# A change to a kernel

A Trainium2 kernel in Tile. Each change is traced through the code before it is run; then its result is given, and at the end why.

## The inputs

The reference program's inputs, by name, type and shape:

~~~text
x: float32 [8, 384, 32, 32]
L0_conv_norm_w: float32 [384]
L0_conv_in_proj_w: float32 [768, 384]
L0_conv_conv1d_w: float32 [384, 4]
L0_conv_conv1d_b: float32 [384]
L0_conv_x_proj_w: float32 [56, 384]
L0_conv_dt_proj_w: float32 [384, 24]
L0_conv_dt_proj_b: float32 [384]
L0_conv_A_log: float32 [384, 16]
L0_conv_D_param: float32 [384]
L0_conv_out_proj_w: float32 [384, 384]
L0_conv_scale_mod: float32 [1]
L0_conv_dw_w: float32 [384, 3, 3]
L0_conv_dw_b: float32 [384]
L0_conv_res_scale: float32 [1]
L1_attn_Wq: float32 [384, 64]
L1_attn_Wk: float32 [384, 64]
L1_attn_Wv: float32 [384, 384]
L1_ffn_c_fc_1: float32 [1536, 32]
L1_ffn_c_fc_2: float32 [1, 12]
L1_ffn_c_proj_1: float32 [32, 1536]
L1_ffn_c_proj_2: float32 [12, 1]
~~~

## The kernel

This version passes the check below.

~~~python
import math
from contextlib import ExitStack
import concourse.bass as bass
import concourse.tile as tile
from concourse import mybir
from concourse._compat import with_exitstack
from concourse.masks import make_causal_mask, make_identity
F32 = mybir.dt.float32
AF = mybir.ActivationFunctionType
ALU = mybir.AluOpType
AX = mybir.AxisListType
P = 128
HB = 512
STEPS = [(1, 1), (1, 0), (0, 0), (0, 1)]
POOL_C = (1, 4, 7)
TMP, SIDE = 5, 5
RUSH = 3.0
START, LATER = -40.0, -8.0
class _Op:
    __slots__ = (
        "eng", "call", "args", "kw", "due", "rush", "seq", "cost", "tail", "bytes", "table", "batch", "tiles", "rank",
        "succ", "left", "ready",
    )
class _Engine:
    def __init__(self, plan, name, real):
        self._plan, self._name, self._real = plan, name, real
    def __getattr__(self, method):
        def record(*args, **kw):
            self._plan.add(self._name, getattr(self._real, method), method, args, kw)
        return record
class Plan:
    SETS = {
        AF.Exp: "natural_log_exp_and_others", AF.Ln: "natural_log_exp_and_others",
        AF.Silu: "silu_and_others", AF.Tanh: "silu_and_others", AF.Gelu: "gelu_and_others",
    }
    SWITCH = 1.3
    SPARE = 99
    HURRY = 16.0
    PATIENCE = 3.0
    HOP = 0.15
    RATE = 260e3
    AHEAD = 9.0
    FAR = 1 << 24
    def __init__(self, nc, tc):
        self.nc, self.tc = nc, tc
        self.ops = []
        self.due = 0.0
        self.rush = 0.0
        self.slots = {}
        self.tags = [None]
        self.batch = None
        self.tensor = _Engine(self, "tensor", nc.tensor)
        self.vector = _Engine(self, "vector", nc.vector)
        self.scalar = _Engine(self, "scalar", nc.scalar)
        self.gpsimd = _Engine(self, "gpsimd", nc.gpsimd)
        self.sync = _Engine(self, "sync", nc.sync)
    def tile(self, pool, shape, tag, bufs=1):
        if tag not in self.slots:
            self.slots[tag] = [
                pool.tile(shape, F32, tag=f"{tag}{i}", name=f"{tag}_{i}") for i in range(bufs)
            ]
        like = self.slots[tag][0]
        pattern, size = [], 1
        for n in reversed(shape[1:]):
            pattern.insert(0, (size, n))
            size *= n
        pattern.insert(0, (like.ap[0][0], shape[0]))
        self.tags.append(tag)
        return bass.AP(like.tensor, like.offset + (len(self.tags) - 1) * self.FAR, pattern)
    def _bind(self, t):
        if not isinstance(t, bass.AP) or t.offset < self.FAR:
            return t
        tile, off = divmod(t.offset, self.FAR)
        return bass.AP(self.slots[self.tags[tile]][self.slot[tile]].tensor, off, t.ap)
    def add(self, eng, call, method, args, kw):
        op = _Op()
        op.eng, op.call, op.args, op.kw = eng, call, args, kw
        op.due, op.rush, op.seq = self.due, self.rush, len(self.ops)
        outs = [args[0]] + [v for k, v in kw.items() if k == "accum_out"]
        ins = [v for v in args[1:] if isinstance(v, bass.AP)]
        ins += [v for k, v in kw.items() if k != "accum_out" and isinstance(v, bass.AP)]
        op.tiles = [(t, True) for t in outs] + [(t, False) for t in ins]
        n = max(math.prod(t.shape[1:]) for t in (outs[0], ins[0]) if len(t.shape) > 1) if ins else 1
        op.tail, op.bytes = self.HOP, 0
        op.table, op.batch = None, self.batch
        if method == "dma_start":
            op.bytes = math.prod(outs[0].shape) * 4
            op.cost = 0.45 if eng == "sync" else 1.0
        elif eng == "tensor":
            once = kw.get("is_transpose") or method == "transpose"
            narrow = outs[0].shape[0] <= 32
            op.cost = (1.3 if once else 0.95 if narrow else 2.0) * max(n, 64) / 1e3
            op.tail += 0.2
        elif eng == "vector":
            scan = method == "tensor_tensor_scan"
            op.cost = 0.14 + (2.09 if scan else 1.04) * n / 1e3
            if method in ("tensor_copy", "bn_aggr"):
                op.cost = 0.16
        elif eng == "scalar":
            aps = sum(1 for k, v in kw.items() if k in ("scale", "bias") and isinstance(v, bass.AP))
            op.cost = 0.21 + 0.714 * n / 1e3 + 0.05 * aps + 0.2 * ("accum_out" in kw)
            if method == "activation":
                op.table = self.SETS.get(args[2])
        elif eng == "gpsimd":
            op.cost = (0.45 + 1.0 * n / 1e3) if len(ins) == 1 else (0.1 + 2.3 * n / 1e3)
        self.ops.append(op)
    def spread(self, gen, a, e):
        marks = [len(self.ops)]
        for _ in gen:
            marks.append(len(self.ops))
        if marks[-1] < len(self.ops):
            marks.append(len(self.ops))
        k = len(marks) - 1
        for i in range(k):
            for op in self.ops[marks[i] : marks[i + 1]]:
                op.due = a + (e - a) * i / k
    def _span(self, t):
        dims = list(t.ap)
        tile, off = divmod(t.offset, self.FAR)
        if t.space != bass.MemoryType.DRAM:
            off %= dims[0][0]
            dims = dims[1:]
        lo = off + sum(min(0, s * (c - 1)) for s, c in dims)
        hi = off + sum(max(0, s * (c - 1)) for s, c in dims) + 1
        return tile, lo, hi
    def _link(self):
        self.ops.sort(key=lambda op: (op.due, op.seq))
        seen, users = {}, {}
        for op in self.ops:
            op.succ, op.left, op.ready = [], 0, 0.0
        for i, op in enumerate(self.ops):
            op.seq = i
            rush = op.rush
            preds = set()
            mine = set()
            for t, write in op.tiles:
                name, lo, hi = self._span(t)
                if not name:
                    continue
                if name not in seen:
                    seen[name] = ([], [])
                    users[name] = 0
                elif self.tags[name] == "w":
                    rush = max(rush, self.HURRY)
                mine.add(name)
                writes, reads = seen[name]
                if t.space == bass.MemoryType.PSUM:
                    lo, hi, write = lo // HB * HB, -(-hi // HB) * HB, True
                preds.update(o for l, h, o in writes if l < hi and lo < h)
                if write:
                    preds.update(o for l, h, o in reads if l < hi and lo < h)
                    writes[:] = [w for w in writes if w[0] < lo or w[1] > hi]
                    reads[:] = [r for r in reads if r[0] < lo or r[1] > hi]
                    writes.append((lo, hi, op))
                else:
                    reads.append((lo, hi, op))
            op.rank = (op.due - rush, i)
            op.tiles = mine
            for name in mine:
                users[name] += 1
            preds.discard(op)
            op.left = len(preds)
            for o in preds:
                o.succ.append(op)
        return users
    def order(self):
        users = self._link()
        tag_of, last = self.tags, {}
        free = {tag: [(0.0, i) for i in range(len(ts))] for tag, ts in self.slots.items()}
        queue = {tag: [] for tag in self.slots}
        for name in users:
            queue[tag_of[name]].append(name)
        self.slot = {}
        engines = ("tensor", "vector", "scalar", "gpsimd", "sync")
        clock = dict.fromkeys(engines, 0.0)
        cand = {e: [op for op in self.ops if op.eng == e and not op.left] for e in engines}
        table, kept = None, 0.0
        drained = 0.0
        batches = {}
        for op in self.ops:
            if op.batch is not None and op.table is not None:
                batches[op.batch] = batches.get(op.batch, 0) + 1
        batch = None
        started = []
        total = len(self.ops)
        def at(op):
            t = op.ready
            for name in op.tiles:
                if name in self.slot:
                    continue
                tag = tag_of[name]
                if not free[tag] or (queue[tag][0] != name and len(free[tag]) < self.SPARE):
                    return None
                t = max(t, min(free[tag])[0])
            if op.table not in (None, table) and batches.get(batch):
                t = max(t, kept + self.PATIENCE)
            return t
        while len(started) < total:
            best = None
            for e in engines:
                ts = [(at(op), op) for op in cand[e]]
                ts = [(t, op) for t, op in ts if t is not None]
                if not ts:
                    continue
                now = max(clock[e], min(t for t, _ in ts))
                if best is None or now < best[0]:
                    best = (now, e, ts)
            assert best, "no instruction can start"
            now, e, ts = best
            op = min((op for t, op in ts if t <= now), key=lambda op: op.rank)
            cand[e].remove(op)
            for name in op.tiles:
                if name in self.slot:
                    continue
                tag = tag_of[name]
                self.slot[name] = min(free[tag])[1]
                free[tag].remove(min(free[tag]))
                queue[tag].remove(name)
            cost = op.cost
            if op.table is not None and op.table != table:
                cost += self.SWITCH
                table = op.table
            started.append((now, op))
            end = clock[e] = now + cost
            done = end + op.tail
            if op.bytes:
                drained = max(drained, end + 0.3) + op.bytes / self.RATE
                done = drained + 1.6
                clock[e] = max(end, drained - self.AHEAD)
            if op.table is not None:
                kept, batch = end, op.batch
                if batch is not None:
                    batches[batch] -= 1
            for name in op.tiles:
                users[name] -= 1
                last[name] = max(last.get(name, 0.0), done)
                if not users[name]:
                    free[tag_of[name]].append((last[name], self.slot[name]))
            for o in op.succ:
                o.left -= 1
                o.ready = max(o.ready, end if o.eng == e and not op.bytes else done)
                if not o.left:
                    cand[o.eng].append(o)
        self.started = started
        return [op for _, op in started]
    def issue(self):
        table = None
        with self.tc.manual_schedule():
            for op in self.order():
                if op.table is not None and op.table != table:
                    table = op.table
                    self.nc.scalar.preload_act_table_set(table)
                args = [self._bind(v) for v in op.args]
                op.call(*args, **{k: self._bind(v) for k, v in op.kw.items()})
@with_exitstack
def conv_attn_kernel(
    ctx: ExitStack,
    tc: tile.TileContext,
    x: bass.AP,
    in_wT: bass.AP,
    out_wT: bass.AP,
    xp_wT: bass.AP,
    dt_wT: bass.AP,
    conv1d_w: bass.AP,
    dw_w: bass.AP,
    a_log: bass.AP,
    vecs: bass.AP,
    row: bass.AP,
    wq: bass.AP,
    wk: bass.AP,
    wv: bass.AP,
    fc1: bass.AP,
    cp1T: bass.AP,
    rope: bass.AP,
    out: bass.AP,
):
    nc = tc.nc
    NB, C, H, W = x.shape
    L = H * W
    NC = C // P
    NS = a_log.shape[1]
    R = dt_wT.shape[0]
    NX = xp_wT.shape[1]
    NJ = cp1T.shape[1]
    NI = C // NJ
    NF = cp1T.shape[0] // P
    NG = P // NJ
    CG = 16
    NE = P // CG
    SG = NS // NE
    NQ = 4
    NU = C // (NQ * CG)
    NT = HB // P
    HR = HB // W
    const = ctx.enter_context(tc.tile_pool(name="const", bufs=1))
    l0 = ctx.enter_context(tc.tile_pool(name="l0", bufs=1))
    l1 = ctx.enter_context(tc.tile_pool(name="l1", bufs=1))
    dram = ctx.enter_context(tc.tile_pool(name="dram", bufs=1, space=bass.MemoryType.DRAM))
    ps_y = ctx.enter_context(tc.tile_pool(name="ps_y", bufs=1, space=bass.MemoryType.PSUM))
    ps_b = ctx.enter_context(tc.tile_pool(name="ps_b", bufs=1, space=bass.MemoryType.PSUM))
    ps_w = ctx.enter_context(tc.tile_pool(name="ps_w", bufs=1, space=bass.MemoryType.PSUM))
    rota = ["w"]
    def bank():
        rota.append(rota.pop(0))
        if rota[-1] == "w":
            return plan.tile(ps_w, [P, HB], "w", 2)
        return plan.tile(ps_b, [P, HB], rota[-1])
    xv = x.rearrange("b (cc p) h w -> b p cc (h w)", p=P)
    ov = out.rearrange("b (cc p) h w -> b cc p (h w)", p=P)
    plan = Plan(nc, tc)
    ident = const.tile([P, P], F32, name="ident")
    make_identity(nc, ident)
    ones = const.tile([P, P], F32, name="ones")
    nc.vector.memset(ones, 1.0)
    eps = const.tile([P, 2], F32, name="eps")
    nc.vector.memset(eps[:, 0:1], 1e-6)
    nc.vector.memset(eps[:, 1:2], 1e-5)
    cmask = const.tile([P, P], F32, name="cmask")
    make_causal_mask(nc, cmask, -1e30)
    def weight(shape, nm):
        return plan.tile(const, shape, nm)
    def load(src, shape, nm, eng=plan.sync):
        t = weight(shape, nm)
        eng.dma_start(t, src)
        return t
    plan.due = START
    vec = load(vecs, [P, 5, NC], "vec")
    v_norm, v_cb, v_dtb, v_d, v_dwb = (vec[:, i] for i in range(5))
    plan.due = START + 0.2
    win = load(in_wT[:, :C].rearrange("(cc p) e -> p cc e", p=P), [P, NC, C], "win")
    cw = load(conv1d_w.rearrange("(cc p) k -> p cc k", p=P), [P, NC, 4], "cw")
    xp = load(xp_wT.rearrange("(cc p) e -> p cc e", p=P), [P, NC, NX], "xp")
    dtw = load(dt_wT, [R, C], "dtw")
    xps = weight([P, NC, NX], "xps")
    plan.vector.tensor_copy(xps[:, :, :R], xp[:, :, :R])
    for w in range(2):
        cols = slice(R + w * NS, R + (w + 1) * NS)
        for cc in range(NC):
            plan.vector.tensor_copy(
                xps[:, cc, cols].rearrange("p (n g) -> p n g", g=SG),
                xp[:, cc, cols].rearrange("p (g n) -> p n g", g=SG),
            )
    nega = weight([P, C // CG, SG], "nega")
    logs = a_log.rearrange("(j c q) n -> j q c n", c=CG, q=NQ)
    for j in range(C // CG // NQ):
        for q in range(NQ):
            for g in range(SG):
                plan.gpsimd.dma_start(
                    nega[:, j * NQ + q, g : g + 1], logs[j, q, :, g * NE : (g + 1) * NE]
                )
    negf = nega.rearrange("p j g -> p (j g)")
    plan.scalar.activation(negf, negf, AF.Exp)
    plan.vector.tensor_scalar_mul(negf, negf, -1.0)
    ddiag = weight([P, NC, P], "ddiag")
    turn = "p (r q) -> p q r"
    for cc in range(NC):
        plan.gpsimd.tensor_scalar(
            ddiag[:, cc].rearrange("p (q r) -> p q r", q=NQ), ident.rearrange(turn, q=NQ),
            v_d[:, cc : cc + 1], None, ALU.mult,
        )
    held = weight([P, CG], "held")
    plan.vector.reduce_sum(held, ident.rearrange("p (c n) -> p c n", n=NE), axis=AX.X)
    sel = weight([P, 2, 2 * CG], "sel")
    plan.vector.memset(sel, 0.0)
    for i in range(2):
        plan.vector.tensor_copy(sel[:, i, i * CG : (i + 1) * CG], held)
    plan.due = LATER
    row_sb = load(row.to_broadcast([P, row.shape[1]]), [P, row.shape[1]], "row_sb")
    rs = row_sb[:, 1:2]
    c2 = row_sb[:, 2 : 2 + NI]
    cp2 = row_sb[:, 2 + NI : 2 + 2 * NI]
    gs = weight([P, 2], "gs")
    plan.vector.tensor_mul(gs[:, 0:1], row_sb[:, 0:1], rs)
    plan.vector.tensor_scalar_mul(gs[:, 1:2], rs, 0.5)
    gsc, hrs = gs[:, 0:1], gs[:, 1:2]
    dww = load(dw_w.rearrange("(cc p) kh kw -> p cc (kh kw)", p=P), [P, NC, 9], "dww")
    raw = plan.tile(l0, [P, NQ, HB], "hs", 5).rearrange("p q t -> p (q t)")[:, : NC * C]
    raw = raw.rearrange("p (cc e) -> p cc e", cc=NC)
    plan.sync.dma_start(raw, in_wT[:, C:].rearrange("(cc p) e -> p cc e", p=P))
    wz = weight([P, NC, C], "wz")
    for cc in range(NC):
        for m in range(NC):
            cols = slice(m * P, (m + 1) * P)
            plan.gpsimd.tensor_copy(
                wz[:, cc, cols].rearrange("p (q r) -> p q r", q=NQ),
                raw[:, cc, cols].rearrange(turn, q=NQ),
            )
    wout = weight([P, NC, C], "wout")
    for cc in range(NC):
        plan.sync.dma_start(
            wout[:, cc], out_wT[cc * P : (cc + 1) * P].rearrange("(r q) e -> q r e", q=NQ)
        )
    wvs = load(wv.rearrange("(cc p) e -> p cc e", p=P), [P, NC, C], "wvs")
    fc1s = load(fc1, [P, NF // NG, P], "fc1s")
    cp1s = load(cp1T.rearrange("(fc p) j -> p fc j", p=P), [P, NF, NJ], "cp1s")
    qk = []
    K = wq.shape[1]
    for nm, w in (("wqs", wq), ("wks", wk)):
        t = weight([P, NC, 2 * K], nm)
        plan.sync.dma_start(t[:, :, :K], w.rearrange("(cc p) k -> p cc k", p=P))
        pairs = t.rearrange("p cc (r i two) -> p cc r i two", r=2, two=2)
        for cc in range(NC):
            plan.vector.tensor_scalar_mul(pairs[:, cc, 1, :, 0], pairs[:, cc, 0, :, 1], -1.0)
            plan.vector.tensor_copy(pairs[:, cc, 1, :, 1], pairs[:, cc, 0, :, 0])
        qk.append(t)
    wqs, wks = qk
    sscale = 1.0 / K**0.5
    fold = weight([P, P], "fold")
    for i in range(2):
        plan.vector.tensor_add(fold[:, i * K : (i + 1) * K], ident[:, :K], ident[:, K:])
    every = weight([P, NJ], "every")
    plan.vector.tensor_add(every, ident[:, :NJ], ident[:, NJ : 2 * NJ])
    for g in range(2, NG):
        plan.vector.tensor_add(every, every, ident[:, g * NJ : (g + 1) * NJ])
    emat = weight([P, NJ, NI], "emat")
    plan.vector.tensor_mul(
        emat,
        every.unsqueeze(2).to_broadcast([P, NJ, NI]),
        cp2.unsqueeze(1).to_broadcast([P, NJ, NI]),
    )
    emat = emat.rearrange("p j i -> p (j i)")
    carry = weight([P, NU * SG, NQ], "carry")
    xn_t, u_t, z_t = {}, {}, {}
    def tmp():
        return plan.tile(l0, [P, HB], "tmp", TMP)
    def load_x(b, h):
        xt = [tmp() for _ in range(NC)]
        for cc in range(NC):
            plan.sync.dma_start(xt[cc], xv[b, :, cc, h * HB : (h + 1) * HB])
        return xt
    def norm_in(b, h):
        xt = load_x(b, h)
        yield
        if b not in xn_t:
            xn_t[b] = plan.tile(l0, [P, NC, L], "xn")
            u_t[b] = plan.tile(l0, [P, NC, L], "u")
        xn, u = xn_t[b], u_t[b]
        cols = slice(h * HB, (h + 1) * HB)
        ms = bank()
        for cc in range(NC):
            plan.scalar.square(xn[:, cc, cols], xt[cc])
            plan.tensor.matmul(ms, ones, xn[:, cc, cols], start=cc == 0, stop=cc == NC - 1)
        plan.scalar.activation(ms, ms, AF.Ln, bias=eps[:, 0:1], scale=1.0 / C)
        plan.scalar.activation(ms, ms, AF.Exp, scale=-0.5)
        for cc in range(NC):
            plan.vector.scalar_tensor_tensor(
                xn[:, cc, cols], xt[cc], v_norm[:, cc : cc + 1], ms, ALU.mult, ALU.mult
            )
        yield
        for m in range(NC):
            pu = bank()
            for cc in range(NC):
                plan.tensor.matmul(
                    pu, win[:, cc, m * P : (m + 1) * P], xn[:, cc, cols],
                    start=cc == 0, stop=cc == NC - 1,
                )
            plan.scalar.copy(u[:, m, cols], pu)
            yield
    sg_t = {}
    def conv(b, h):
        xn = xn_t[b]
        for cc in range(NC):
            img = xn[:, cc].rearrange("p (h w) -> p h w", w=W)
            cols = slice(h * HB, (h + 1) * HB)
            pc = bank()
            sv = pc.rearrange("p (h w) -> p h w", w=W)
            plan.scalar.activation(
                pc, xn[:, cc, cols], AF.Identity,
                bias=v_dwb[:, cc : cc + 1], scale=dww[:, cc, 4:5],
            )
            for k in (0, 1, 2, 3, 5, 6, 7, 8):
                dy, dx = k // 3 - 1, k % 3 - 1
                r0, r1 = max(h * HR, -dy), min((h + 1) * HR, H - dy)
                c0, c1 = max(0, -dx), min(W, W - dx)
                o = sv[:, r0 - h * HR : r1 - h * HR, c0:c1]
                plan.vector.scalar_tensor_tensor(
                    o, img[:, r0 + dy : r1 + dy, c0 + dx : c1 + dx],
                    dww[:, cc, k : k + 1], o, ALU.mult, ALU.add,
                )
            sg = sg_t[b, h, cc] = tmp()
            plan.scalar.copy(sg, pc)
            yield
    lx_t, zs_t = {}, {}
    def local(b, h):
        cols = slice(h * HB, (h + 1) * HB)
        lx = lx_t[b, h] = plan.tile(dram, [C, HB], "lx", 4)
        for cc in range(NC):
            xt = tmp()
            plan.sync.dma_start(xt, xv[b, :, cc, cols])
            sg = sg_t[b, h, cc]
            plan.scalar.activation(sg, sg, AF.Identity, bias=hrs, scale=hrs)
            plan.gpsimd.tensor_mul(sg, sg, xn_t[b][:, cc, cols])
            plan.gpsimd.tensor_add(xt, xt, sg)
            plan.sync.dma_start(lx[cc * P : (cc + 1) * P], xt)
            yield
    def gate(b, h):
        z = z_t[b, h] = plan.tile(l0, [P, NC, HB], "uc", 2)
        for m in range(NC):
            pz = bank()
            for cc in range(NC):
                plan.tensor.matmul(
                    pz, wz[:, cc, m * P : (m + 1) * P],
                    xn_t[b][:, cc, h * HB : (h + 1) * HB],
                    start=cc == 0, stop=cc == NC - 1,
                )
            plan.scalar.copy(z[:, m], pz)
            yield
    def keep_gate(b, h):
        zs = zs_t[b, h] = plan.tile(dram, [P, NC, HB], "zs", 4)
        plan.sync.dma_start(zs, z_t[b, h])
    uc_t, prep_t = {}, {}
    def conv_tokens(b, si):
        d, h = STEPS[si]
        t0 = h * HB
        u = u_t[b]
        uc = uc_t[b, si] = plan.tile(l0, [P, NC, HB], "uc", 2)
        for cc in range(NC):
            pc = bank()
            plan.scalar.activation(
                pc, u[:, cc, t0 : t0 + HB], AF.Identity,
                bias=v_cb[:, cc : cc + 1], scale=cw[:, cc, 3:4],
            )
            for k in (2, 1, 0):
                s = k - 3 if d == 0 else 3 - k
                a, e = max(t0, -s), min(t0 + HB, L - s)
                o = pc[:, a - t0 : e - t0]
                plan.vector.scalar_tensor_tensor(
                    o, u[:, cc, a + s : e + s], cw[:, cc, k : k + 1], o, ALU.mult, ALU.add
                )
            plan.scalar.copy(uc[:, cc], pc)
            yield
    def prepare(b, si):
        uc = uc_t[b, si]
        ud = plan.tile(dram, [C, HB], "ud", 8)
        for cc in range(NC):
            plan.sync.dma_start(ud[cc * P : (cc + 1) * P], uc[:, cc])
        px = bank()
        for cc in range(NC):
            plan.tensor.matmul(px[:NX], xps[:, cc], uc[:, cc], start=cc == 0, stop=cc == NC - 1)
        xd = plan.tile(l0, [NX, HB], "xd")
        plan.scalar.copy(xd, px[:NX])
        bd = plan.tile(dram, [2 * NS, HB], "bd", 8)
        plan.sync.dma_start(bd, xd[R:])
        yield
        kept = [plan.tile(dram, [NC * 2 * CG, NQ * HB], nm, 8) for nm in ("dd", "db")]
        for cc in range(NC):
            pd = bank()
            plan.tensor.matmul(pd, dtw[:, cc * P : (cc + 1) * P], xd[:R], start=True, stop=True)
            sp, dl = tmp(), tmp()
            bias = v_dtb[:, cc : cc + 1]
            plan.scalar.activation(sp, pd, AF.Abs, bias=bias)
            plan.scalar.activation(dl, pd, AF.Relu, bias=bias)
            plan.scalar.activation(sp, sp, AF.Exp, scale=-1.0)
            plan.scalar.activation(sp, sp, AF.Ln, bias=ones[:, 0:1])
            plan.gpsimd.tensor_add(dl, dl, sp)
            plan.gpsimd.tensor_mul(uc[:, cc], uc[:, cc], dl)
            for kd, t in zip(kept, (dl, uc[:, cc])):
                rows = kd[cc * 2 * CG : (cc + 1) * 2 * CG]
                plan.sync.dma_start(rows.rearrange("r (q t) -> (r q) t", q=NQ), t)
            yield
        prep_t[b, si] = (ud, bd, *kept)
    y_t = {}
    def side():
        return plan.tile(l0, [P, HB], "side", SIDE)
    def scan(b, si):
        d, h = STEPS[si]
        ud, bd, dd, db = prep_t[b, si]
        save, restore = si in (0, 2), si in (1, 3)
        n_u = NU * SG
        t0 = (4 * b + si) * n_u
        spread = {}
        for w, nm, bufs, due in ((0, "br", 2, t0 - 4.0), (1, "cr", 1, t0 - 1.5)):
            plan.due = due
            spread[nm] = plan.tile(l0, [P, SG, HB], nm, bufs)
            rows = bd[w * NS : (w + 1) * NS].rearrange("(n g) t -> n (g t)", g=SG)
            plan.sync.dma_start(
                spread[nm].rearrange("p g t -> p (g t)"),
                rows.unsqueeze(0).to_broadcast([CG, NE, SG * HB]),
            )
        br, cr = spread["br"], spread["cr"]
        cb = []
        for g in range(SG):
            plan.due = t0 + g - 0.3
            cb.append(plan.tile(ps_b, [P, HB], "cb", SG))
            plan.scalar.copy(cb[g], cr[:, g])
        for k in range(n_u):
            q, g = divmod(k, SG)
            cc, part = divmod(q, 2)
            t = t0 + k
            if g == 0:
                rows = slice(q * CG, (q + 1) * CG)
                wide = [CG, NE, NQ * HB]
                plan.due = t - 3.6
                du = plan.tile(l0, [P, NQ, HB], "hs", 5)
                plan.sync.dma_start(
                    du.rearrange("p q t -> p (q t)"), db[rows].unsqueeze(1).to_broadcast(wide)
                )
                plan.due = t - 3.4
                dl = []
                for i in range(0, NQ, 2):
                    dl.append(plan.tile(l0, [P, 2, HB], "dl", 3))
                    plan.sync.dma_start(
                        dl[-1].rearrange("p q t -> p (q t)"),
                        dd[rows, i * HB : (i + 2) * HB].unsqueeze(1).to_broadcast([CG, NE, 2 * HB]),
                    )
                if part == 0:
                    plan.due = t - 2.0
                    ut = side()
                    plan.sync.dma_start(ut, ud[cc * P : (cc + 1) * P])
                    if si >= 2:
                        y0 = side()
                        plan.sync.dma_start(y0, y_t[b, h, cc])
                    plan.due, plan.rush = t + 0.5, RUSH
                    y = plan.tile(ps_y, [P, HB], "y")
                    plan.tensor.matmul(y, ddiag[:, cc], ut, start=True, stop=False,
                                       skip_group_check=True)
                    if si >= 2:
                        plan.tensor.matmul(y, ident, y0, start=False, stop=False,
                                           skip_group_check=True)
                    plan.rush = 0.0
            plan.due = t - 1.5
            hs = du if g == SG - 1 else plan.tile(l0, [P, NQ, HB], "hs", 5)
            plan.gpsimd.tensor_mul(hs, du, br[:, g].unsqueeze(1).to_broadcast([P, NQ, HB]))
            for i in range(NQ):
                j = (2 * cc + part) * NQ + i
                plan.due = t + (-0.8, -0.6, -0.4, 0.01)[i]
                da = plan.tile(ps_b, [P, HB], "da", 3)
                plan.scalar.activation(da, dl[i // 2][:, i % 2], AF.Exp, scale=nega[:, j, g : g + 1])
                plan.due = t + 0.18 * i
                o, a = hs[:, i], da
                if d:
                    o, a = o[:, ::-1], a[:, ::-1]
                init = carry[:, k, i : i + 1] if restore else 0.0
                plan.vector.tensor_tensor_scan(o, a, o, init, ALU.mult, ALU.add)
            if save:
                plan.due, plan.rush = t + 0.6, RUSH
                plan.scalar.copy(carry[:, k], hs[:, :, 0 if d else HB - 1])
                plan.rush = 0.0
            plan.due = t + 0.7
            if k in POOL_C:
                plan.gpsimd.tensor_mul(hs, hs, cr[:, g].unsqueeze(1).to_broadcast([P, NQ, HB]))
            else:
                plan.vector.tensor_mul(hs, hs, cb[g].unsqueeze(1).to_broadcast([P, NQ, HB]))
            plan.due, plan.rush = t + 1.2, RUSH
            done = part == 1 and g == SG - 1
            for i in range(NQ):
                plan.tensor.matmul(
                    y[i * 2 * CG : (i + 1) * 2 * CG], sel[:, part], hs[:, i],
                    start=False, stop=done, skip_group_check=True,
                )
            plan.rush = 0.0
            if done:
                if si < 2:
                    plan.due, plan.rush = t + 1.25, RUSH
                    ys = side()
                    plan.scalar.copy(ys, y)
                    plan.rush = 0.0
                    y_t[b, h, cc] = plan.tile(dram, [P, HB], "yd", 8)
                    plan.sync.dma_start(y_t[b, h, cc], ys)
                else:
                    plan.due = t - 1.0
                    if cc == 0:
                        yz_t[b, h] = []
                    yz = side()
                    yz_t[b, h].append(yz)
                    plan.sync.dma_start(yz, zs_t[b, h][:, cc])
                    plan.due, plan.rush = t + 1.25, RUSH
                    plan.vector.scalar_tensor_tensor(yz, y, gsc, yz, ALU.mult, ALU.mult)
                    plan.rush = 0.0
    yz_t = {}
    def project(b, h, t1):
        yz = yz_t[b, h]
        lx = []
        for cc in range(NC):
            lx.append(tmp())
            plan.sync.dma_start(lx[cc], lx_t[b, h][cc * P : (cc + 1) * P])
        yield
        for i in range(NT):
            cols = slice(i * P, (i + 1) * P)
            po = bank()
            for cc in range(NC):
                plan.tensor.matmul(
                    po[:, :C], yz[cc][:, cols], wout[:, cc], start=cc == 0, stop=False,
                    skip_group_check=True,
                )
            for cc in range(NC):
                plan.tensor.matmul(
                    po[:, cc * P : (cc + 1) * P], lx[cc][:, cols], ident,
                    start=False, stop=cc == NC - 1, is_transpose=True, skip_group_check=True,
                )
            plan.scalar.copy(t1[:, h * NT + i], po[:, :C])
            yield
    def token_norm(t1, ti0):
        mv = plan.tile(l1, [P, NT, 2], "mv")
        for i in range(NT):
            st = plan.tile(l1, [P, nc.vector.BN_STATS_DIM], "st", 2)
            plan.vector.bn_stats(st, t1[:, ti0 + i])
            plan.vector.bn_aggr(mv[:, i], st)
        nrm = plan.tile(l1, [P, 2, NT], "nrm", 2)
        plan.scalar.activation(nrm[:, 0], mv[:, :, 1], AF.Ln, bias=eps[:, 1:2])
        plan.scalar.activation(nrm[:, 0], nrm[:, 0], AF.Exp, scale=-0.5)
        plan.gpsimd.tensor_scalar_mul(nrm[:, 1], mv[:, :, 0], -1.0)
        plan.gpsimd.tensor_mul(nrm[:, 1], nrm[:, 1], nrm[:, 0])
        return nrm
    def normed(t1, ti0, nrm, i):
        xt = plan.tile(l1, [P, C], "xt", 2)
        plan.scalar.activation(
            xt, t1[:, ti0 + i], AF.Identity,
            scale=nrm[:, 0, i : i + 1], bias=nrm[:, 1, i : i + 1],
        )
        return xt
    kv_t = {}
    def attention(b, hh, t1):
        if b not in kv_t:
            kv_t[b] = (
                plan.tile(l1, [P, L], "k"),
                plan.tile(l1, [P, L // P, C], "v"),
            )
        k_all, v_all = kv_t[b]
        half = slice(hh * HB, (hh + 1) * HB)
        nrm = token_norm(t1, hh * NT)
        yield
        xT = plan.tile(l1, [P, NG, HB], "gl")[:, :NC]
        for i in range(NT):
            xt = normed(t1, hh * NT, nrm, i)
            pt = bank()
            for cc in range(NC):
                plan.tensor.transpose(
                    pt[:, cc * P : (cc + 1) * P], xt[:, cc * P : (cc + 1) * P], ident
                )
            plan.scalar.copy(
                xT[:, :, i * P : (i + 1) * P],
                pt[:, :C].rearrange("p (cc t) -> p cc t", cc=NC),
            )
            yield
        cs = tmp()
        plan.sync.dma_start(cs, rope[:, half])
        def turned(w, nm):
            dst = plan.tile(l1, [P, HB], "q")
            pq = bank()
            for cc in range(NC):
                plan.tensor.matmul(pq, w[:, cc], xT[:, cc], start=cc == 0, stop=cc == NC - 1)
            plan.vector.tensor_mul(dst, pq, cs)
            return dst
        kp = turned(wks, "kp")
        yield
        pk = bank()
        plan.tensor.matmul(pk, fold, kp, start=True, stop=True)
        plan.scalar.copy(k_all[:, half], pk)
        yield
        q = turned(wqs, "q")
        yield
        for i in range(NT):
            pv = bank()
            for cc in range(NC):
                plan.tensor.matmul(
                    pv[:, :C], xT[:, cc, i * P : (i + 1) * P], wvs[:, cc],
                    start=cc == 0, stop=cc == NC - 1,
                )
            plan.scalar.copy(v_all[:, hh * NT + i], pv[:, :C])
            yield
        for i in range(NT):
            ti = hh * NT + i
            spans = [(s, min(s + HB, (ti + 1) * P)) for s in range(0, (ti + 1) * P, HB)]
            ng = len(spans)
            sm = plan.tile(l1, [P, 8], "sm", 2)
            scores = []
            for g, (s0, s1) in enumerate(spans):
                pg = bank()
                diag = g == ng - 1
                plan.tensor.matmul(
                    pg[:, : s1 - s0], q[:, i * P : (i + 1) * P], k_all[:, s0:s1],
                    start=True, stop=not diag,
                )
                if diag:
                    plan.tensor.matmul(
                        pg[:, s1 - s0 - P : s1 - s0], ident, cmask, start=False, stop=True
                    )
                plan.vector.reduce_max(sm[:, g : g + 1], pg[:, : s1 - s0], axis=AX.X)
                scores.append(pg)
            if ng == 2:
                plan.vector.reduce_max(sm[:, 3:4], sm[:, 0:2], axis=AX.X)
            top = sm[:, 3:4] if ng == 2 else sm[:, 0:1]
            plan.vector.tensor_scalar_mul(sm[:, 2:3], top, -sscale)
            pr = plan.tile(l1, [P, L], "p", 2)
            for g, (s0, s1) in enumerate(spans):
                plan.scalar.activation(
                    pr[:, s0:s1], scores[g][:, : s1 - s0], AF.Exp,
                    bias=sm[:, 2:3], scale=sscale, accum_out=sm[:, 4 + g : 5 + g],
                )
            yield
            total = sm[:, 4:5]
            if ng == 2:
                total = sm[:, 7:8]
                plan.vector.reduce_sum(total, sm[:, 4:6], axis=AX.X)
            plan.vector.reciprocal(sm[:, 6:7], total)
            pT = plan.tile(l1, [P, L], "p", 2)
            for s0, s1 in spans:
                pg = bank()
                for s in range(s0, s1, P):
                    plan.tensor.transpose(pg[:, s - s0 : s - s0 + P], pr[:, s : s + P], ident)
                plan.scalar.copy(pT[:, s0:s1], pg[:, : s1 - s0])
            yield
            pa = bank()
            for j in range(ti + 1):
                plan.tensor.matmul(
                    pa[:, :C], pT[:, j * P : (j + 1) * P], v_all[:, j],
                    start=j == 0, stop=j == ti,
                )
            plan.vector.scalar_tensor_tensor(
                t1[:, ti], pa[:, :C], sm[:, 6:7], t1[:, ti], ALU.mult, ALU.add
            )
            yield
    def feed_forward(b, hh, t1, direct=False):
        nrm = token_norm(t1, hh * NT)
        yield
        px = bank()
        for i in range(NT):
            xt = normed(t1, hh * NT, nrm, i).rearrange("p (j i) -> p j i", i=NI)
            plan.gpsimd.tensor_mul(xt, xt, c2.unsqueeze(1).to_broadcast([P, NJ, NI]))
            xr = plan.tile(l1, [P, NG + 1, NJ], "xr", 2)
            plan.vector.reduce_sum(xr[:, NG], xt, axis=AX.X)
            plan.gpsimd.tensor_copy(
                xr[:, :NG], xr[:, NG : NG + 1].to_broadcast([P, NG, NJ])
            )
            plan.tensor.transpose(
                px[:, i * P : (i + 1) * P], xr[:, :NG].rearrange("p g j -> p (g j)"), ident
            )
            yield
        xrT = plan.tile(l1, [P, HB], "q")
        plan.scalar.copy(xrT, px)
        po = bank()
        for f0 in range(0, NF, NG):
            gl = plan.tile(l1, [P, NG, HB], "gl")
            for g in range(NG):
                ph = bank()
                plan.tensor.matmul(
                    ph, fc1s[g * NJ : (g + 1) * NJ, f0 // NG], xrT[g * NJ : (g + 1) * NJ],
                    start=True, stop=True,
                )
                if direct:
                    plan.batch = ("gelu", b, hh)
                    plan.scalar.activation(gl[:, g], ph, AF.Gelu)
                    plan.batch = None
                else:
                    plan.scalar.copy(gl[:, g], ph)
                yield
            if not direct:
                glf = gl.rearrange("p g t -> p (g t)")
                plan.scalar.activation(glf, glf, AF.Gelu)
            for g in range(NG):
                plan.tensor.matmul(
                    po[g * NJ : (g + 1) * NJ], cp1s[:, f0 + g], gl[:, g],
                    start=f0 == 0, stop=f0 + NG >= NF, skip_group_check=True,
                )
            yield
        ob = plan.tile(l1, [P, HB], "q")
        plan.scalar.copy(ob, po)
        yield
        for cc in range(NC):
            pf = bank()
            plan.tensor.matmul(
                pf, emat[:, cc * P : (cc + 1) * P], ob, start=True, stop=False,
                skip_group_check=True,
            )
            for i in range(NT):
                plan.tensor.matmul(
                    pf[:, i * P : (i + 1) * P],
                    t1[:, hh * NT + i, cc * P : (cc + 1) * P], ident,
                    start=False, stop=i == NT - 1, is_transpose=True, skip_group_check=True,
                )
            os = tmp()
            plan.scalar.copy(os, pf)
            plan.sync.dma_start(ov[b, cc, :, hh * HB : (hh + 1) * HB], os)
            yield
    def activated(at, silus, tanhs=()):
        plan.due, plan.batch = at, ("silu", at)
        for t in silus:
            f = t.rearrange("p a b -> p (a b)")
            plan.scalar.activation(f, f, AF.Silu)
        for sg in tanhs:
            plan.scalar.activation(sg, sg, AF.Tanh, scale=0.5)
        plan.batch = None
    def local_branch(b, h, a, e):
        plan.spread(gate(b, h), a, a + 0.4 * (e - a))
        plan.spread(conv(b, h), a + 0.15 * (e - a), a + 0.85 * (e - a))
        m = a + 0.86 * (e - a)
        activated(m, [z_t[b, h]], [sg_t[b, h, cc] for cc in range(NC)])
        plan.due = m + 0.01
        keep_gate(b, h)
        plan.spread(local(b, h), m + 0.02, e)
    LAST = 12.0
    PER = 4 * NU * SG
    for b in range(NB):
        B = b * PER
        if b == 0:
            plan.spread(norm_in(b, 1), START + 0.1, START + 2)
            plan.spread(conv_tokens(b, 0), START + 2.1, START + 4)
            activated(START + 4, [uc_t[b, 0]])
            plan.spread(prepare(b, 0), START + 4.1, START + 6)
            plan.spread(norm_in(b, 0), START + 6.1, START + 8)
            plan.spread(conv_tokens(b, 1), START + 8.1, START + 10)
            activated(START + 10, [uc_t[b, 1]])
            plan.spread(prepare(b, 1), 1, 4)
            plan.spread(conv_tokens(b, 2), 4, 6)
            plan.spread(conv_tokens(b, 3), 6, 8)
            activated(8, [uc_t[b, 2], uc_t[b, 3]])
            plan.spread(prepare(b, 2), 8.1, 11)
            plan.spread(prepare(b, 3), 11, 14)
            local_branch(b, 0, 14, 20)
            local_branch(b, 1, 20, 25)
        else:
            first, rate = (25.0, 0.47) if b == 1 else (B - PER, 1.0)
            def at(v):
                return first + rate * v
            plan.spread(norm_in(b, 1), at(2), at(7))
            plan.spread(norm_in(b, 0), at(7), at(12))
            plan.spread(conv_tokens(b, 0), at(12), at(15))
            plan.spread(conv_tokens(b, 1), at(15), at(18))
            activated(at(18), [uc_t[b, 0], uc_t[b, 1]])
            plan.spread(prepare(b, 0), at(18.1), at(20))
            plan.spread(prepare(b, 1), at(20), at(23))
            plan.spread(conv_tokens(b, 2), at(23), at(26))
            plan.spread(conv_tokens(b, 3), at(26), at(29))
            activated(at(29), [uc_t[b, 2], uc_t[b, 3]])
            plan.spread(prepare(b, 2), at(29.1), at(31))
            plan.spread(prepare(b, 3), at(31), at(33))
            local_branch(b, 0, at(33), at(40))
            local_branch(b, 1, at(40), at(47))
        last = b == NB - 1
        t1 = plan.tile(l1, [P, L // P, C], "t1")
        for si, (d, h) in enumerate(STEPS):
            e = B + (si + 1) * NU * SG
            scan(b, si)
            if si >= 2:
                if last and si == 3:
                    rota[:] = ["w", "da", "cb", "w", "da", "cb", "da"]
                plan.rush = LAST if last else 0.0
                plan.spread(project(b, h, t1), e + 0.45, e + 2.4)
                plan.rush = 0.0
        if last:
            rota[:] = ["w"]
            plan.rush = LAST
            plan.spread(attention(b, 0, t1), B + 38.5, B + 40.5)
            plan.spread(feed_forward(b, 0, t1), B + 40.5, B + 43)
            plan.rush = 0.0
            rota[:] = ["w", "da", "cb", "w", "da", "cb", "da"]
            plan.spread(attention(b, 1, t1), B + 62, B + 74)
            plan.spread(feed_forward(b, 1, t1, True), B + 74, B + 83)
        else:
            late = (39, 54, 62, 74, 83) if b < NB - 2 else (39, 50, 56, 66, 72)
            plan.spread(attention(b, 0, t1), B + late[0], B + late[1])
            plan.spread(feed_forward(b, 0, t1), B + late[1], B + late[2])
            plan.spread(attention(b, 1, t1), B + late[2], B + late[3])
            plan.spread(feed_forward(b, 1, t1), B + late[3], B + late[4])
    plan.issue()
def _arrays(i):
    import numpy as np
    a = {k: np.asarray(v) for k, v in i.items()}
    C = a["x"].shape[1]
    L = a["x"].shape[2] * a["x"].shape[3]
    K = a["L1_attn_Wq"].shape[1]
    NJ = a["L1_ffn_c_fc_1"].shape[1]
    def channels(name):
        return a[name].reshape(-1, 128).T
    f32 = np.float32
    inv = f32(1.0) / f32(10000.0) ** (np.arange(0, K, 2, dtype=f32) / f32(K))
    ang = (np.arange(L, dtype=f32)[:, None] * inv).astype(f32)
    ang = np.repeat(ang, 2, axis=-1).T
    vecs = [channels(n) for n in (
        "L0_conv_norm_w", "L0_conv_conv1d_b", "L0_conv_dt_proj_b", "L0_conv_D_param", "L0_conv_dw_b",
    )]
    rows = [a[n].reshape(-1) for n in (
        "L0_conv_scale_mod", "L0_conv_res_scale", "L1_ffn_c_fc_2", "L1_ffn_c_proj_2",
    )]
    fc1 = a["L1_ffn_c_fc_1"].reshape(-1, 128 // NJ, 128, NJ).transpose(1, 3, 0, 2)
    return {
        "x": a["x"],
        "in_wT": a["L0_conv_in_proj_w"].T,
        "out_wT": a["L0_conv_out_proj_w"].T,
        "xp_wT": a["L0_conv_x_proj_w"].T,
        "dt_wT": a["L0_conv_dt_proj_w"].T,
        "conv1d_w": a["L0_conv_conv1d_w"],
        "dw_w": a["L0_conv_dw_w"],
        "a_log": a["L0_conv_A_log"],
        "vecs": np.stack(vecs, axis=1),
        "row": np.concatenate(rows)[None, :],
        "wq": a["L1_attn_Wq"],
        "wk": a["L1_attn_Wk"],
        "wv": a["L1_attn_Wv"],
        "fc1": fc1.reshape(128, -1, 128),
        "cp1T": a["L1_ffn_c_proj_1"].T,
        "rope": np.concatenate([np.cos(ang), np.sin(ang)], axis=0).astype(f32),
    }
def kernel(**inputs):
    import numpy as _np
    import concourse.bacc as _bacc
    import concourse.tile as _tile
    from concourse import mybir as _mybir
    from concourse.bass_utils import run_bass_kernel_spmd as _run
    nc = _bacc.Bacc("TRN2", target_bir_lowering=False, num_devices=1)
    arrays, args = {}, []
    for name, a in _arrays(inputs).items():
        a = _np.ascontiguousarray(a)
        arrays[f"in_{name}_dram"] = a
        args.append(
            nc.dram_tensor(
                f"in_{name}_dram", a.shape, _mybir.dt.from_np(a.dtype), kind="ExternalInput"
            ).ap()
        )
    args.append(
        nc.dram_tensor(
            "out_0_dram", inputs["x"].shape, _mybir.dt.float32, kind="ExternalOutput"
        ).ap()
    )
    with _tile.TileContext(nc) as tc:
        conv_attn_kernel(tc, *args)
    r = _run(nc, [arrays], core_ids=[0])
    return r.results[0]["out_0_dram"]
~~~

## The check

Each version is built for the chip and then run in the instruction-level simulator with its race detector on. The run must end, and the outputs must be finite and agree with the reference within bounds. A version can fail by a data race, a semaphore race, a deadlock, NaN or inf, wrong values, a read of memory that it has not written, or a refusal by the build. The simulator fills memory that was never written with NaN and refuses most reads of bytes that still belong to an earlier tile. Tile gives a tile its slot at its first write; tiles of one tag take their slots in the order in which the code first writes them, while other ready work may be reordered; a deadlock over slots is found when the kernel is built. The race detector takes semaphore waits and drains, with what follows from them, as order. Queue order serves between TensorE's matmuls and transposes, except in the row-tile case below; on another engine it does not order a compute instruction's write after an earlier compute instruction's read, whatever the distance. It also counts as data races, when nothing orders them, two engines on one PSUM bank and 32-partition quadrant, reads included; two matmuls from different row tiles of one tiling mode into one bank and quadrant; and two Pool instructions in which different Q7 cores both read or both write the same 16 partitions, the cores being counted from each operand's start partition. A wait on an engine's compute instruction covers its earlier compute instructions. Most reads of SBUF or PSUM bytes last written under another tensor's name are refused, padding included.

## Change 1, to the kernel above

~~~diff
--- before.py
+++ after.py
@@ -14,6 +14,7 @@
 STEPS = [(1, 1), (1, 0), (0, 0), (0, 1)]
 POOL_C = (1, 4, 7)
 TMP, SIDE = 5, 5
+REPS = 1
 RUSH = 3.0
 START, LATER = -40.0, -8.0
 class _Op:
@@ -118,7 +119,7 @@
         dims = list(t.ap)
         tile, off = divmod(t.offset, self.FAR)
         if t.space != bass.MemoryType.DRAM:
-            off %= dims[0][0]
+            off %= self.slots[self.tags[tile]][0].ap[0][0] if tile else dims[0][0]
             dims = dims[1:]
         lo = off + sum(min(0, s * (c - 1)) for s, c in dims)
         hi = off + sum(max(0, s * (c - 1)) for s, c in dims) + 1
@@ -328,7 +329,6 @@
     v_norm, v_cb, v_dtb, v_d, v_dwb = (vec[:, i] for i in range(5))
     plan.due = START + 0.2
     win = load(in_wT[:, :C].rearrange("(cc p) e -> p cc e", p=P), [P, NC, C], "win")
-    cw = load(conv1d_w.rearrange("(cc p) k -> p cc k", p=P), [P, NC, 4], "cw")
     xp = load(xp_wT.rearrange("(cc p) e -> p cc e", p=P), [P, NC, NX], "xp")
     dtw = load(dt_wT, [R, C], "dtw")
     xps = weight([P, NC, NX], "xps")
@@ -340,6 +340,27 @@
                 xps[:, cc, cols].rearrange("p (n g) -> p n g", g=SG),
                 xp[:, cc, cols].rearrange("p (g n) -> p n g", g=SG),
             )
+    KT = conv1d_w.shape[1]
+    BC = P // KT
+    cw = weight([P, 2, C // BC], "cw")
+    taps = conv1d_w.rearrange("(i c) k -> c k i", c=BC)
+    for k in range(KT):
+        plan.gpsimd.dma_start(cw[k::KT, 0], taps[:, k])
+        plan.gpsimd.dma_start(cw[k::KT, 1], taps[:, KT - 1 - k])
+    same = weight([P, BC], "same")
+    plan.vector.reduce_sum(same, ident.rearrange("p (c k) -> p c k", k=KT), axis=AX.X)
+    cwt = weight([P, 2, C // BC, BC], "cwt")
+    for d in (1, 0):
+        for i in range(C // BC):
+            plan.vector.tensor_scalar_mul(cwt[:, d, i], same, cw[:, d, i : i + 1])
+    UP = KT - 1
+    up = plan.tile(dram, [C, L + 2 * UP], "up")
+    none = weight([P, NC, UP], "none")
+    plan.vector.memset(none, 0.0)
+    for at in (0, L + UP):
+        plan.gpsimd.dma_start(
+            up[:, at : at + UP].rearrange("(cc p) t -> p cc t", p=P), none
+        )
     nega = weight([P, C // CG, SG], "nega")
     logs = a_log.rearrange("(j c q) n -> j q c n", c=CG, q=NQ)
     for j in range(C // CG // NQ):
@@ -420,7 +441,7 @@
     )
     emat = emat.rearrange("p j i -> p (j i)")
     carry = weight([P, NU * SG, NQ], "carry")
-    xn_t, u_t, z_t = {}, {}, {}
+    xn_t, z_t = {}, {}
     def tmp():
         return plan.tile(l0, [P, HB], "tmp", TMP)
     def load_x(b, h):
@@ -433,8 +454,7 @@
         yield
         if b not in xn_t:
             xn_t[b] = plan.tile(l0, [P, NC, L], "xn")
-            u_t[b] = plan.tile(l0, [P, NC, L], "u")
-        xn, u = xn_t[b], u_t[b]
+        xn = xn_t[b]
         cols = slice(h * HB, (h + 1) * HB)
         ms = bank()
         for cc in range(NC):
@@ -454,7 +474,9 @@
                     pu, win[:, cc, m * P : (m + 1) * P], xn[:, cc, cols],
                     start=cc == 0, stop=cc == NC - 1,
                 )
-            plan.scalar.copy(u[:, m, cols], pu)
+            u = tmp()
+            plan.scalar.copy(u, pu)
+            plan.sync.dma_start(up[m * P : (m + 1) * P, UP + h * HB : UP + (h + 1) * HB], u)
             yield
     sg_t = {}
     def conv(b, h):
@@ -509,25 +531,31 @@
         zs = zs_t[b, h] = plan.tile(dram, [P, NC, HB], "zs", 4)
         plan.sync.dma_start(zs, z_t[b, h])
     uc_t, prep_t = {}, {}
-    def conv_tokens(b, si):
-        d, h = STEPS[si]
-        t0 = h * HB
-        u = u_t[b]
-        uc = uc_t[b, si] = plan.tile(l0, [P, NC, HB], "uc", 2)
-        for cc in range(NC):
-            pc = bank()
-            plan.scalar.activation(
-                pc, u[:, cc, t0 : t0 + HB], AF.Identity,
-                bias=v_cb[:, cc : cc + 1], scale=cw[:, cc, 3:4],
-            )
-            for k in (2, 1, 0):
-                s = k - 3 if d == 0 else 3 - k
-                a, e = max(t0, -s), min(t0 + HB, L - s)
-                o = pc[:, a - t0 : e - t0]
-                plan.vector.scalar_tensor_tensor(
-                    o, u[:, cc, a + s : e + s], cw[:, cc, k : k + 1], o, ALU.mult, ALU.add
-                )
-            plan.scalar.copy(uc[:, cc], pc)
+    def conv_tokens(b, h, dirs):
+        a, e = (0 if 0 in dirs else UP), HB + (UP if 1 in dirs else 0)
+        for d in dirs:
+            uc_t[b, STEPS.index((d, h))] = plan.tile(l0, [P, NC, HB], "uc", 2)
+        for cc in range(NC):
+            rep = plan.tile(l0, [P, P // BC, HB + UP], "rep", REPS)
+            for i in range(P // BC):
+                row = up[cc * P + i * BC : cc * P + (i + 1) * BC]
+                src = bass.AP(
+                    row.tensor, row.offset + h * HB + a, [row.ap[0], (1, KT), (1, e - a)]
+                )
+                plan.sync.dma_start(rep[:, i, a:e], src)
+            yield
+            for d in dirs:
+                pc = bank()
+                for i in range(P // BC):
+                    plan.tensor.matmul(
+                        pc[i * BC : (i + 1) * BC], cwt[:, d, cc * (P // BC) + i],
+                        rep[:, i, d * UP : d * UP + HB],
+                        start=True, stop=True, skip_group_check=True,
+                    )
+                plan.scalar.activation(
+                    uc_t[b, STEPS.index((d, h))][:, cc], pc, AF.Identity,
+                    bias=v_cb[:, cc : cc + 1],
+                )
             yield
     def prepare(b, si):
         uc = uc_t[b, si]
@@ -634,7 +662,7 @@
                 plan.vector.tensor_tensor_scan(o, a, o, init, ALU.mult, ALU.add)
             if save:
                 plan.due, plan.rush = t + 0.6, RUSH
-                plan.scalar.copy(carry[:, k], hs[:, :, 0 if d else HB - 1])
+                plan.vector.tensor_copy(carry[:, k], hs[:, :, 0 if d else HB - 1])
                 plan.rush = 0.0
             plan.due = t + 0.7
             if k in POOL_C:
@@ -895,18 +923,17 @@
         B = b * PER
         if b == 0:
             plan.spread(norm_in(b, 1), START + 0.1, START + 2)
-            plan.spread(conv_tokens(b, 0), START + 2.1, START + 4)
+            plan.spread(conv_tokens(b, 1, (1,)), START + 2.1, START + 4)
             activated(START + 4, [uc_t[b, 0]])
             plan.spread(prepare(b, 0), START + 4.1, START + 6)
             plan.spread(norm_in(b, 0), START + 6.1, START + 8)
-            plan.spread(conv_tokens(b, 1), START + 8.1, START + 10)
-            activated(START + 10, [uc_t[b, 1]])
+            plan.spread(conv_tokens(b, 0, (1, 0)), START + 8.1, START + 10)
+            activated(START + 10, [uc_t[b, 1], uc_t[b, 2]])
             plan.spread(prepare(b, 1), 1, 4)
-            plan.spread(conv_tokens(b, 2), 4, 6)
-            plan.spread(conv_tokens(b, 3), 6, 8)
-            activated(8, [uc_t[b, 2], uc_t[b, 3]])
-            plan.spread(prepare(b, 2), 8.1, 11)
-            plan.spread(prepare(b, 3), 11, 14)
+            plan.spread(prepare(b, 2), 4, 7)
+            plan.spread(conv_tokens(b, 1, (0,)), 7, 10)
+            activated(10, [uc_t[b, 3]])
+            plan.spread(prepare(b, 3), 10.1, 14)
             local_branch(b, 0, 14, 20)
             local_branch(b, 1, 20, 25)
         else:
@@ -915,16 +942,14 @@
                 return first + rate * v
             plan.spread(norm_in(b, 1), at(2), at(7))
             plan.spread(norm_in(b, 0), at(7), at(12))
-            plan.spread(conv_tokens(b, 0), at(12), at(15))
-            plan.spread(conv_tokens(b, 1), at(15), at(18))
-            activated(at(18), [uc_t[b, 0], uc_t[b, 1]])
-            plan.spread(prepare(b, 0), at(18.1), at(20))
-            plan.spread(prepare(b, 1), at(20), at(23))
-            plan.spread(conv_tokens(b, 2), at(23), at(26))
-            plan.spread(conv_tokens(b, 3), at(26), at(29))
-            activated(at(29), [uc_t[b, 2], uc_t[b, 3]])
-            plan.spread(prepare(b, 2), at(29.1), at(31))
-            plan.spread(prepare(b, 3), at(31), at(33))
+            plan.spread(conv_tokens(b, 1, (1, 0)), at(12), at(16))
+            activated(at(16), [uc_t[b, 0], uc_t[b, 3]])
+            plan.spread(prepare(b, 0), at(16.1), at(19))
+            plan.spread(prepare(b, 3), at(19), at(22))
+            plan.spread(conv_tokens(b, 0, (1, 0)), at(22), at(26))
+            activated(at(26), [uc_t[b, 1], uc_t[b, 2]])
+            plan.spread(prepare(b, 1), at(26.1), at(29))
+            plan.spread(prepare(b, 2), at(29), at(32))
             local_branch(b, 0, at(33), at(40))
             local_branch(b, 1, at(40), at(47))
         last = b == NB - 1
~~~

### Trace

1. The diff, hunk by hunk.
- `REPS = 1`: one slot for the new tag `rep`.
- `_span`: the row pitch now comes from the slot tensor, not from dim 0 of the operand.
- The old `cw` load goes.
- New `cw`, `same`, `cwt`, `none` in `const`, a DRAM tile `up`, 8 tap DMAs and 2 pad DMAs on the GpSimd queue.
- The SBUF tile `u` and `u_t` go.
- `norm_in` copies `pu` to a `tmp` tile and stores it to `up`.
- `conv_tokens` loads `rep` from `up`, runs four matmuls into a `w` bank and adds the bias on ScalarE.
- The `carry` copy moves from ScalarE to VectorE.
- Two schedule hunks: new due times and a new order of `uc` tiles.

2. Shapes. PSUM holds y 1 + w 2 + da 3 + cb SG = 8 banks, so SG = 2. `prepare(1,0)` ends at 34.4, before `t0 - 4`, and attention at B+38.5 follows `project` at B+3·n_u+2.4. Both hold for n_u = 12, so NU = 6, C = 384, NC = 3, PER = 48. Also L = 1024, KT = 4, BC = 32, UP = 3, `cw` is [128,2,12] and `up` is [384,1030].

3. Do the values match the old convolution? `rep[4c+k, i, j] = up[ch, h*512 + j + k]`, and up column x holds u[x−3]. For d = 0 the matmul reads j = t', which gives u[t+k−3] with tap k, the old `s = k - 3`. For d = 1 it reads j = t'+3, which gives u[t+k] with `taps[:, KT - 1 - k]`, the old `s = 3 - k`. `same[p,c]` is 1 where p//4 = c. `cwt[:, d, cc*4+i]` holds channels (cc·4+i)·32+c, which land on partition i·32+c of chunk cc. The arithmetic agrees.

4. Is every byte read from `up` and `rep` written first?
- b=0, h=1, dirs (1,): a=3, e=515, columns 515 to 512+514+3 = 1029, the last column. 515..1026 come from `norm_in(0,1)`, 1027..1029 from the pad DMA due at START+0.2.
- h=0, dirs (1,0): columns 0..517, that is the pad, half 0 (due START+6.1 on), and three columns of half 1.
- h=1, dirs (0,): columns 512..1026, due at 7, both halves stored.
- The matmuls read `rep` 3:515 for d=1 and 0:512 for d=0, inside a:e each time.

`up` is one tile for all batches. Stores of batch 1 begin after 25.9 and the last read of batch 0 is due before 10, so `_link` puts them behind it. No stale read shows.

5. PSUM. Four matmuls with `start=True` write `pc[0:32]` to `pc[96:128]`. The Trainium skill, PSUM — Partial Sum Buffer, says a first matmul clears bits only on the quadrants it writes, and each is a complete group. All contract over 128 rows, so they are column tiles of one row tile. The ScalarE reader touches the same bank, which Tile serializes. Operands start at multiples of 4 bytes (i·515+3 elements).

6. SBUF, near the limit, in bytes per partition. Removed: `u` 12288, old `cw` 64. Added: `rep` 4·515·4 = 8240 → 8256, `cwt` 3072, `same` 128, `cw` 96, `none` 36 → 64. That is −12352 + 11616 = −736, so the total shrinks.

7. Can slots run out in `order`? `uc` has 2 slots. uc0 is released by `prepare(0,0)` before uc1 and uc2 are taken at START+8.1. uc3 at 7 follows `prepare(0,1)`. For b=1, uc0 and uc3 are released by at(22), when uc1 and uc2 start. `tmp` has 5: each `u` lives for a copy and a DMA after the three `xt` are consumed. The tightest new point is 37.6: three `lx` of `project(0, h=0)` (live to 38.01) plus `sp` and `dl` of `prepare(1,1)` make exactly 5. `rep` is freed by the matmuls of the step after its load. The slot uses traced here fit in due order, so `no instruction can start` is likely not reached.

8. `carry` copy. It now sits on VectorE behind the four scans that write `hs` and before the `tensor_mul` that overwrites it. Queue order does not cover either pair, but all name the same Tile tensor and Tile places the waits. Both operands are SBUF fp32 from partition 0.

9. Destination of the tap DMAs: `cw[k::KT, 0]` is 32 partitions with a dim 0 step of 4 rows, 12 contiguous elements each. The partition step is in the leading dim, the one the DGE takes partitions from. With the new pitch 24, `_span` gives 0..12 and 12..24 for every k, so the writes chain and the `cwt` reads follow the last. k = 0..3 fills all 128 partitions. How the builder and Tile treat a stepped partition slice is not printed, so this stays a possible fault.

10. Source of the tap DMAs: `taps = conv1d_w.rearrange("(i c) k -> c k i", c=BC)`, and `taps[:, k]` has pattern [(4,32),(128,12)]. The last dim steps 128 elements with count 12, so no two elements of a run are adjacent. The Trainium skill, DMA: Bandwidth & Descriptors, says such a last dim turns into one descriptor per element and tells the author to rearrange so that it is contiguous. The count is 384 per DMA, far below any descriptor limit, so a hang is not the concern. All other DMAs in the kernel end in a unit-step run or a run of one: the `nega` load is cut per `g` into `g : g + 1`, `rep` ends in (1, e−a), the pads in 3 contiguous elements. These 8 transfers are the only ones against the rule, and `dma_start` is called with no argument or context that marks them as intended. The builder's check itself is not printed, and the Trainium skill does not say whether it refuses.

11. Weighing. Values, coverage, PSUM, space and slots close in steps 3 to 8. No fault is certain from the printed lines. Two open points remain, both in `plan.gpsimd.dma_start(cw[k::KT, 0], taps[:, k])`, due at START+0.2 and so met during `plan.issue()`, before any simulation. The strided last dim ranks first, since it breaks a stated rule on every schedule, and the stepped partition slice second. Either would show as a refusal at build. If both are accepted, the version should pass, its riskiest read being column 1029 of `up`, closed by the pad DMA at `L + UP`. The forecast is a refusal by the build, held with moderate confidence.

Verdict before the run: the build refuses it (chance of passing: 30 in 100).

### Result

The version passed the check.

## Why change 1 passed

A near version read memory that it had not written, or went out of bounds:

~~~text
RuntimeError: Attempt to read data for sbuf tensor cw_0_95 (id: 15) accessed memory that's partially uninitialized
~~~

From that version to this one:

~~~diff
--- before.py
+++ after.py
@@ -120,5 +120,5 @@
         tile, off = divmod(t.offset, self.FAR)
         if t.space != bass.MemoryType.DRAM:
-            off %= dims[0][0]
+            off %= self.slots[self.tags[tile]][0].ap[0][0] if tile else dims[0][0]
             dims = dims[1:]
         lo = off + sum(min(0, s * (c - 1)) for s, c in dims)
~~~

The weakest place is the fill of `cw` through `cw[k::KT, 0]` and `cw[k::KT, 1]`. The rule comes from the code: `_link` orders two operations on an SBUF tile only where their `_span` ranges overlap, and `issue` emits them in the order found. `cw` is [128,2,12] by derivation (C = 384, KT = 4), pitch 24. The stepped slice has a dim 0 step of 4·24 = 96 and an offset of k·24, plus 12 for the second half.

With the near version's `off %= dims[0][0]` the modulus is 96, so the writes are filed at 0..12 and 12..24 for k = 0, then 24..48, 48..72 and 72..96. The reads `cw[:, d, i : i + 1]` lie inside 0..24 and link only to the k = 0 pair. `tensor_scalar_mul(cwt[:, d, i], same, cw[:, d, i : i + 1])` could be issued before the other six DMAs, with 96 of 128 partitions unwritten. That fits `cw_0_95 ... partially uninitialized`; the message names the tensor only, and this line is the only reader of `cw` in the changed kernel.

`off %= self.slots[self.tags[tile]][0].ap[0][0]` takes the modulus 24. All four writes of a half share one range, chain, and precede the reads. The earlier kernel loaded `cw` whole, where both moduli agree. How a chip handles these strided DMAs: not run.

The trace in hindsight. Step 10 raised the wrong fault and step 11 ranked it first: "it breaks a stated rule on every schedule". The row cited stands among rules for kernel authors and states a cost, one descriptor per element. Step 10 itself admitted "the Trainium skill does not say whether it refuses" and counted 384 elements per DMA, far from any limit, so the forecast rested on an assumed builder check.

"These 8 transfers are the only ones against the rule" is true of a strided last dim, but in this kernel the build did not refuse them. The `nega` loads write `nega[:, j * NQ + q, g : g + 1]`, one element per partition, so element-sized transfers already stood in the passing kernel. The build accepted both the strided source and the stepped partition slice.

Step 9 reached the line that mattered, "With the new pitch 24 ... the writes chain", yet step 11 named column 1029 of `up` as the riskiest read instead of `cw`. Step 2's "`prepare(1,0)` ends at 34.4" is the old schedule's `at(20)`; the change moves it to `at(19)`, 33.9, which leaves the derived shapes as they are.

To carry over. When a change fills a tile through a stepped partition slice such as `cw[k::KT, 0]` in a kernel with its own dependency tracker, compute by hand the range the tracker files for every k and check that each reader links to all the writers. A DMA with a strided last dim is a descriptor cost in the skill's table, and for one into a Tile tile such as `cw` it alone gives no ground to forecast a refusal.
